# A change to a kernel

A Trainium2 kernel in raw Bass. Each change is traced through the code before it is run; then its result is given, and at the end why.

## The kernel

This version passes the check below. Parts that the changes do not touch are left out, as marked.

~~~python
from contextlib import ExitStack
import concourse.bass as bass
from concourse import mybir
F32 = mybir.dt.float32
F32R = mybir.dt.float32r
I32 = mybir.dt.int32
U32 = mybir.dt.uint32
ALU = mybir.AluOpType
ACT = mybir.ActivationFunctionType
AX_X = mybir.AxisListType.X
P = 128
BATCH, CTX = 16, 512
# ... lines 13 to 43 left out
ROUND_TILES = (3, 3, 3, 3, 3, 3, 3, 2)
ROUNDS = len(ROUND_TILES)
ROUND = max(ROUND_TILES)
TILES_BEFORE = [sum(ROUND_TILES[:n]) for n in range(ROUNDS + 1)]
# ... lines 48 to 60 left out
LATE_Z = 9
# ... lines 62 to 109 left out
def build(nc, x0, x1, wt, pos, bias, wqkv, wagg, bagg, consts, ew, ei, w1, w2, z0, out):
    with ExitStack() as ctx:
# ... lines 112 to 125 left out
        hb = sb("hb", [P, 4, 2, P])
# ... lines 127 to 165 left out
        zs = sb("zs", [P, ROUND, ROW])
# ... lines 167 to 201 left out
        w1_now = sb("w1_now", [P, ROUND, FFN])
        w2_now = sb("w2_now", [P, ROUND, FC, P])
        hidT = sb("hidT", [P, ROUND, FC, P])
        zsT = sb("zsT", [P, ROUND, P])
        y_sb = sb("y_sb", [P, 2, ROUND, P])
# ... lines 207 to 236 left out
        eps_added, rstd_ready, hb_ready = sem("eps_added"), sem("rstd_ready"), sem("hb_ready")
# ... lines 238 to 248 left out
        agg_done, h1_ready = sem("agg_done"), sem("h1_ready")
# ... lines 250 to 265 left out
        def _(sp):
# ... lines 267 to 321 left out
            for c in range(BATCH + 1):
# ... lines 323 to 329 left out
                if 0 <= n < ROUNDS - 2:
# ... lines 331 to 341 left out
        def _(pool):
# ... lines 343 to 361 left out
            def keep_h(b):
                pool.wait_ge(z_ready, b * 2 + 2)
                if b > 3:
                    pool.wait_ge(h1_ready, b - 3)
                g.tensor_tensor(hb[:, b % 4], h_sb[:], bagg_sb[:].unsqueeze(1).to_broadcast([P, 2, P]),
                                ALU.add).then_inc(hb_ready, 1)
            def ffn_rstd(b):
                pool.wait_ge(mv2_ready, 2 * b + 2)
                g.tensor_tensor(var_eps2[:], mv2[:, :, 1], eps_t[:], ALU.add).then_inc(eps2_added, 1)
                pool.wait_ge(eps2_added, b + 1)
                g.tensor_tensor(rstd2[:], var_eps2[:], mhalf_t[:], ALU.pow).then_inc(rstd2_ready, 1)
            def two_rows(b):
                pool.wait_ge(z2_ready, 2 * b + 2)
                if b == 0:
                    pool.wait_ge(routed, 1)
                    pool.wait_ge(z_cleared, 16)
                    pool.wait_ge(pairs_ready, 1)
                z = z2[:, b % 2]
                g.tensor_copy(z[:, :, 1, 0:P], z[:, :, 0, 0:P]).then_inc(z2_twice, 1)
                ids = ids_t[:].rearrange("p (t b) k -> p t b k", t=2)
                g.tensor_copy(z[:, :, :, ID], ids[:, :, b, :]).then_inc(z2_twice, 1)
                weights = ew_sb[:].rearrange("p (t b) k -> p t b k", t=2)
                g.tensor_copy(z[:, :, :, WEIGHT], weights[:, :, b, :]).then_inc(z2_twice, 1)
                pool.wait_ge(z2_twice, 3 * b + 3)
            def scatter(b, t, k):
                n, col = ffn_rows(b, t), table(b, t) * TOP_K + k
                g.indirect_dma_start(
                    z_dram, bass.IndirectOffsetOnAxis(ap=slot_u[0:n, col:col + 1], axis=0),
                    z2[0:n, b % 2, t, k, :], None).then_inc(scattered[b % 2], 16)
            def first_scores(b, blk):
                pool.wait_ge(s1_done, 2 * b + blk + 1)
            def second_scores(b, blk):
                pool.wait_ge(s2_done, 2 * b + blk + 1)
            def scatter_y(n, i):
                if not (0 <= n < ROUNDS and i < ROUND_TILES[n]):
                    return
                if n == ROUNDS - 1:
                    pool.wait_ge(y_last, i + 1)
                else:
                    pool.wait_ge(y_ready, TILES_BEFORE[n] + i + 1)
                if i == 0:
                    pool.wait_ge(idx_ready, n + 1)
                if i:
                    pool.wait_ge(y_out[n % 2], 16 * (sum(ROUND_TILES[n % 2:n:2]) + i))
                elif n:
                    pool.wait_ge(y_out[(n - 1) % 2], 16 * sum(ROUND_TILES[(n - 1) % 2:n:2]))
                else:
                    pool.wait_ge(first_stored, 32 * FFN_B)
                at = TILES_BEFORE[n] + i
                g.indirect_dma_start(rows, bass.IndirectOffsetOnAxis(ap=idx_u[:, at:at + 1], axis=0),
                                     y_sb[:, n % 2, i, :], None, compute_op=ALU.add).then_inc(y_out[n % 2], 16)
            def fetch_w1(n, lo, hi):
                if not 0 <= n < ROUNDS:
                    return
                for i in range(lo, min(hi, ROUND_TILES[n])):
                    e = pool.value_load(te_i[0:1, TILES_BEFORE[n] + i:TILES_BEFORE[n] + i + 1],
                                        min_val=0, max_val=EXPERTS - 1)
                    if n:
                        pool.wait_ge(hid_done, TILES_BEFORE[n - 1] + i + 1)
                    g.tensor_copy(w1_now[:, i, :],
                                  w1_sb[:, bass.ds(e, 1), :].rearrange("p a f -> p (a f)")).then_inc(w1_ready, 1)
            def fetch_w2(n):
                if not 0 <= n < ROUNDS:
                    return
                for i in range(ROUND_TILES[n]):
                    e = pool.value_load(te_i[0:1, TILES_BEFORE[n] + i:TILES_BEFORE[n] + i + 1],
                                        min_val=0, max_val=EXPERTS - 1)
                    if n:
                        pool.wait_ge(y_done, n)
                    g.tensor_copy(w2_now[:, i].rearrange("p c d -> p (c d)"),
                                  w2_sb[:, bass.ds(e, 1), :, :].rearrange("p a c d -> p (a c d)")).then_inc(w2_ready, 1)
            for c in range(-2, BATCH):
                n, b = c - E0, c - 2
                if n == 0:
                    pool.wait_ge(w1_in, 16)
                    pool.wait_ge(tok_done, len(UNITS))
                    fetch_w1(0, 0, ROUND)
                paced = c < BATCH - 1
                if 0 <= b - 1 < FFN_B - 1:
                    first_scores(c, 0)
# ... lines 442 to 448 stand in the diff
                        first_scores(c, 1)
                    scatter(b, 0, 0)
                    if paced:
                        second_scores(c, 0)
                    scatter(b, 0, 1)
                    if b == FFN_B - 1:
                        scatter(b, 1, 0)
                if 0 < n <= ROUNDS and paced:
# ... lines 457 to 463 stand in the diff
                if c + 2 < BATCH:
                    stage1(c + 2)
# ... lines 466 to 478 stand in the diff
                if 0 <= c - 1 < FFN_B:
                    ffn_rstd(c - 1)
        @block.scalar
        def _(act):
            s = nc.scalar
            def h_copy(b):
                act.wait_ge(h_turned, b + 1)
                if b:
                    act.wait_ge(hb_ready, b)
                    act.wait_ge(z_ready, 2 * b)
                s.copy(h_sb[:], m_ps[:, 1, 0:2 * P].rearrange("p (t d) -> p t d", t=2)).then_inc(h_ready, 1)
            def zT_copy(b):
                act.wait_ge(z_turned, b + 1)
                s.copy(zT[:], m_ps[:, 2, 0:N]).then_inc(zT_ready, 1)
            def q_high(b):
                if b in DOUBLED:
                    act.wait_ge(q_d_ready, 2 * (b - DOUBLED[0]) + 2)
                else:
                    act.wait_ge(q_done, b + 1)
                s.copy(q_hi[:, b % 2, :, 0:N], q_src(b)).then_inc(q_hi_ready, 1)
            def k_high(b):
                act.wait_ge(k_done, b + 1)
                s.activation(k_a[:, b % 2, :, 0:N], m_ps[:, 1, 0:2 * N].rearrange("p (u n) -> p u n", u=2),
                             ACT.Copy, scale=c_sb[:, C_SGN:C_SGN + 1]).then_inc(k_hi_ready, 1)
            def exps(b, blk):
                n = TILE_N[blk]
                act.wait_ge(s2_done, 2 * b + blk + 1)
                for f in range(2):
                    s.activation(probs[0:n, blk, 2 * f:2 * f + 2].rearrange("p t u n -> p t (u n)"),
                                 s_ps[0:n, 2 * f:2 * f + 2, 0:2 * NE], ACT.Exp,
                                 scale=DH ** -0.5).then_inc(probs_ready, 1)
            def half_nmaxT_copy(b):
                act.wait_ge(max_placed, b + 1)
                s.copy(nmaxT[0:64], e_ps[0:64, 0:NE]).then_inc(max_half, 1)
            def o_raw_copy(b):
                act.wait_ge(pv_done, b + 1)
                if b:
                    act.wait_ge(o_tok_ready, b)
                s.copy(o_raw[:].rearrange("p r j i -> p r (j i)")[:, :, 0:N],
                       m_ps[:, 0, 0:2 * N].rearrange("p (r n) -> p r n", r=2)).then_inc(o_raw_ready, 1)
            def late_v_copy(b):
                act.wait_ge(v_done, b + 1)
                s.copy(v_aug[:, b % 2, :, :, 0:DH],
                       m_ps[:, 0, 0:2 * P].rearrange("p (t h d) -> p t h d", t=2, h=HEADS)).then_inc(v_ready, 1)
            def weigh_y(n):
                if not 0 <= n < ROUNDS - 1:
                    return
                act.wait_ge(y_done, n + 1)
                if n >= 2:
                    act.wait_ge(y_out[n % 2], 16 * sum(ROUND_TILES[n % 2:n:2]))
                act.wait_ge(slot_w_ready, n + 1)
                for i in range(ROUND_TILES[n]):
                    at = TILES_BEFORE[n] + i
                    s.activation(y_sb[:, n % 2, i, :], e_ps[:, i * P:(i + 1) * P], ACT.Copy,
                                 scale=slot_w[:, at:at + 1]).then_inc(y_ready, 1)
            def late_zsT_copy(n):
                if not 0 < n < ROUNDS:
                    return
                m = ROUND_TILES[n]
                act.wait_ge(zs_turned, n + 1)
                s.copy(zsT[:, 0:m, :].rearrange("p i s -> p (i s)"), e_ps[:, 0:m * P]).then_inc(zsT_ready, 1)
            def last_y(i):
                n, at = ROUNDS - 1, TILES_BEFORE[ROUNDS - 1] + i
                act.wait_ge(y_last_done, i + 1)
                if i == 0:
                    act.wait_ge(y_out[n % 2], 16 * sum(ROUND_TILES[n % 2:n:2]))
                    act.wait_ge(slot_w_ready, n + 1)
                s.activation(y_sb[:, n % 2, i, :], e_ps[:, i * P:(i + 1) * P], ACT.Copy,
                             scale=slot_w[:, at:at + 1]).then_inc(y_last, 1)
            def last_exps(b):
                act.wait_ge(w1_ready, N_TILES)
                for i, (banks, f, blk) in enumerate(zip(SECOND, (0, 0, 1, 1), (0, 1, 0, 1))):
                    n = TILE_N[blk]
                    if i == 2:
                        o_raw_copy(b - 1)
                    act.wait_ge(s2_done, 2 * b + i + 1)
                    s.activation(last_probs[0:n, blk, 2 * f:2 * f + 2].rearrange("p t u n -> p t (u n)"),
                                 pair_of(banks)[0:n, :, 0:2 * NE], ACT.Exp, scale=DH ** -0.5).then_inc(probs_ready, 1)
            def gelu(n, i):
                if not (0 <= n < ROUNDS and i < ROUND_TILES[n]):
# ... lines 559 to 597 left out
            for c in range(-2, BATCH):
                n = c - E0
                experts = 0 <= n < ROUNDS
# ... lines 601 to 605 left out
                if 0 <= c + 1 < LATE_Z:
# ... lines 607 to 614 left out
                if LATE_Z <= c + 1 < BATCH:
# ... lines 616 to 638 left out
                if n == ROUNDS - 1:
# ... lines 640 to 644 left out
                if n == ROUNDS - 1:
# ... lines 646 to 651 left out
        def _(dve):
# ... lines 653 to 744 left out
            def late_h_copy(b):
                dve.wait_ge(h_turned, b + 1)
                dve.wait_ge(hb_ready, b)
# ... lines 748 to 768 left out
                dve.wait_ge(k_hi_ready, b + 1)
                unit = c_sb[:, C_SEL:C_UP].rearrange("p (u n) -> p u n", u=2)[:, :, 0:1]
                v.scalar_tensor_tensor(out=k_b[:, b % 2, :, 0:N], in0=k_a[:, b % 2, :, 0:N].bitcast(F32),
                                       scalar=c_sb[:, C_UP:C_UP + 1], in1=unit.to_broadcast([P, 2, N]),
                                       op0=ALU.mult, op1=ALU.add).then_inc(k_b_ready, 1)
            def k_low(b):
                dve.wait_ge(k_hi_ready, b + 1)
                v.scalar_tensor_tensor(out=k_a[:, b % 2, :, 0:N],
                                       in0=m_ps[:, 1, 0:2 * N].rearrange("p (u n) -> p u n", u=2),
                                       scalar=c_sb[:, C_LOW:C_LOW + 1], in1=k_a[:, b % 2, :, 0:N].bitcast(F32),
                                       op0=ALU.mult, op1=ALU.add).then_inc(k_ready, 1)
            def v_copy(b):
                dve.wait_ge(v_done, b + 1)
                if b < 2:
                    dve.wait_ge(pads_set, 2)
                v.tensor_copy(v_aug[:, b % 2, :, :, 0:DH],
                              m_ps[:, 0, 0:2 * P].rearrange("p (t h d) -> p t h d", t=2, h=HEADS)).then_inc(v_ready, 1)
            def maxima(b, blk):
                n = TILE_N[blk]
                dve.wait_ge(s1_done, 2 * b + blk + 1)
                for f in range(2):
                    src = s_ps[0:n, 2 * f:2 * f + 2, 0:2 * NE].rearrange("p t (u n) -> p t u n", u=2)[:, :, :, 0:N]
                    v.tensor_reduce(nmax[0:n, blk, 2 * f:2 * f + 2, DH:DH + 2], src, AX_X, ALU.max,
                                    negate=True).then_inc(max_ready, 1)
            def last_maxima(b):
                for i, (banks, f, blk) in enumerate(zip(FIRSTS, (0, 0, 1, 1), (0, 1, 0, 1))):
                    n = TILE_N[blk]
                    dve.wait_ge(s1_done, 2 * b + i + 1)
                    src = pair_of(banks)[0:n, :, 0:2 * NE].rearrange("p t (u n) -> p t u n", u=2)[:, :, :, 0:N]
                    v.tensor_reduce(nmax[0:n, blk, 2 * f:2 * f + 2, DH:DH + 2], src, AX_X, ALU.max,
                                    negate=True).then_inc(max_ready, 1)
            def take_max(b):
                dve.wait_ge(max_placed, b + 1)
                v.scalar_tensor_tensor(out=q_lo[:, b % 2, :, 0:N], in0=q_lo[:, b % 2, :, 0:N].bitcast(F32),
                                       scalar=c_sb[:, C_UP:C_UP + 1],
                                       in1=m_ps[:, 2, 0:N].unsqueeze(1).to_broadcast([P, 2, N]),
                                       op0=ALU.mult, op1=ALU.add).then_inc(max_in, 1)
            def nmaxT_copy(b):
                dve.wait_ge(max_placed, b + 2)
                v.tensor_copy(nmaxT[64:P], e_ps[64:P, 0:NE]).then_inc(nmaxT_ready, 1)
            def turn(b):
                dve.wait_ge(o_raw_ready, b + 1)
                v.transpose(o_tok[:].rearrange("p r j i -> p (r j i)"),
                            o_raw[:].rearrange("p r j i -> p (r j i)")).then_inc(o_tok_ready, 1)
            def norm(b):
                dve.wait_ge(o_tok_ready, b + 1)
                v.reciprocal(rden[:], o_tok[:, :, :, DH]).then_inc(rden_ready, 1)
                dve.wait_ge(rden_ready, b + 1)
                v.tensor_tensor(o_sb[:].rearrange("p j r d -> p r j d"), o_tok[:, :, :, 0:DH],
                                rden[:].unsqueeze(3).to_broadcast([P, 2, NB, DH]), ALU.mult).then_inc(o_ready, 1)
                dve.wait_ge(o_ready, b + 1)
                if b:
                    dve.wait_ge(agg_done, b)
                v.transpose(o_T[:], o_sb[:].rearrange("p j r d -> p (j r d)")).then_inc(oT_ready, 1)
            def residual(b):
                dve.wait_ge(agg_done, b + 1)
                dve.wait_ge(hb_ready, b + 1)
                if b < FFN_B:
                    dst = h1k[:, b]
                else:
                    dst = h1[:, b % 2]
                    if b - 2 >= FFN_B:
                        dve.wait_ge(stored[b % 2], 32 * ((b - FFN_B) // 2))
                src = e_ps[:, 2 * P:4 * P] if b == BATCH - 2 else m_ps[:, 2, 0:2 * P]
                v.tensor_tensor(dst, src.rearrange("p (t d) -> p t d", t=2), hb[:, b % 4], ALU.add).then_inc(h1_ready, 1)
            def last_pads(b):
                dve.wait_ge(o_raw_ready, b)
                dve.wait_ge(probs_ready, 4 * b + 1)
                v.memset(m_ps[:, 0:2, N:32 * NB], 1.0).then_inc(pads_set, 1)
            def last_norm(b):
                for r in range(2):
                    dve.wait_ge(pv_done, b + 1 + r)
                    v.transpose(o_tok[:, r].rearrange("p j i -> p (j i)"), m_ps[:, r, 0:32 * NB]).then_inc(o_tok_ready, 1)
                    dve.wait_ge(o_tok_ready, b + 1 + r)
                    v.reciprocal(rden[:, r], o_tok[:, r, :, DH]).then_inc(rden_ready, 1)
                    dve.wait_ge(rden_ready, b + 1 + r)
                    v.tensor_tensor(o_sb[:, :, r, :], o_tok[:, r, :, 0:DH],
                                    rden[:, r].unsqueeze(2).to_broadcast([P, NB, DH]), ALU.mult).then_inc(o_ready, 1)
                dve.wait_ge(o_ready, b + 2)
                dve.wait_ge(agg_done, b)
                v.transpose(o_T[:], o_sb[:].rearrange("p j r d -> p (j r d)")).then_inc(oT_ready, 1)
            def last_residual(b):
                dve.wait_ge(stored[b % 2], 32 * ((b - FFN_B) // 2))
                for t in range(2):
                    n = TILE_N[t]
                    dve.wait_ge(agg_done, b + 1 + t)
                    v.tensor_tensor(h1[0:n, b % 2, t, :], s_ps[0:n, t, 0:P], hb[0:n, b % 4, t, :],
                                    ALU.add).then_inc(h1_ready, 1)
            def ffn_stats(b):
                dve.wait_ge(h1_ready, b + 1)
                for t in range(2):
                    v.bn_stats(stats2[:, t, :], h1k[:, b, t, :]).then_inc(stats2_ready, 1)
                dve.wait_ge(stats2_ready, 2 * b + 2)
                for t in range(2):
                    v.bn_aggr(mv2[:, t, :], stats2[:, t, :]).then_inc(mv2_ready, 1)
            def ffn_z(b):
                dve.wait_ge(rstd2_ready, b + 1)
                if b >= 2:
                    dve.wait_ge(scattered[b % 2], 16 * TOP_K * 2 * (b // 2))
                for t in range(2):
                    v.tensor_scalar(z2[:, b % 2, t, 0, 0:P], h1k[:, b, t, :], mv2[:, t, 0:1], rstd2[:, t:t + 1],
                                    ALU.subtract, ALU.mult).then_inc(z2_ready, 1)
            def zsT_evac(n):
                if not 0 <= n < ROUNDS:
                    return
                m = ROUND_TILES[n]
                dve.wait_ge(zs_turned, n + 1)
                v.tensor_copy(zsT[:, 0:m, :].rearrange("p i s -> p (i s)"), e_ps[:, 0:m * P]).then_inc(zsT_ready, 1)
            def slots_of(n):
                if not 0 <= n < ROUNDS:
                    return
                m = ROUND_TILES[n]
                v.tensor_copy(slot_w[:, TILES_BEFORE[n]:TILES_BEFORE[n + 1]], zs[:, 0:m, WEIGHT]).then_inc(slot_w_ready, 1)
                v.tensor_scalar(idx_u[:, TILES_BEFORE[n]:TILES_BEFORE[n + 1]], zs[:, 0:m, ID], c_sb[:, C_FREE:C_FREE + 1], None,
                                ALU.min).then_inc(idx_ready, 1)
            lo_x(0)
            lo_x(1)
            lo_w(0)
            lo_w(1)
            lo_x(2)
            lo_x(3)
            lo_w(2)
            lo_w(3)
            lo_x(4)
            lo_x(5)
            lo_w(4)
            lo_w(5)
            lo_w(6)
            lo_w(7)
            prepare_comb()
            hT_evac(0)
            prepare_consts()
            route_onehot()
            hT_evac(1)
            route_ahead()
            route_tiles()
            hT_evac(2)
            for c in range(-2, BATCH + 1):
                n = c - E0
                if (c - 1, 1) in UNIT_ENDS:
                    hT_evac(UNIT_ENDS[(c - 1, 1)])
                if c == BATCH - 1:
                    last_maxima(c)
                elif 0 <= c < BATCH:
                    maxima(c, 0)
                if c == 0:
                    v_copy(0)
                    lo_x(7)
                if 0 <= c - 2 < FFN_B:
                    ffn_z(c - 2)
                if n == 0:
                    zsT_evac(0)
                    slots_of(0)
                if c + 1 >= LATE_Z and c + 1 < BATCH:
                    ln_z(c + 1)
                if 0 <= c < BATCH - 1:
                    maxima(c, 1)
                if c == BATCH:
                    last_norm(c - 1)
                    residual(c - 2)
                    last_residual(c - 1)
                    continue
                if c == BATCH - 1:
                    nmaxT_copy(c)
                elif c >= 0:
                    take_max(c)
# ... lines 935 to 965 left out
                if c + 2 < min(LATE_Z, BATCH):
# ... lines 967 to 983 left out
        def _(pe):
# ... lines 985 to 1033 left out
            def h_turn(b):
# ... lines 1035 to 1038 left out
                if 0 <= n < ROUNDS:
# ... lines 1040 to 1213 left out
            def zs_turn(n):
                if not 0 <= n < ROUNDS:
# ... lines 1216 to 1225 left out
            def hidden(n, i):
                if not (0 <= n < ROUNDS and i < ROUND_TILES[n]):
# ... lines 1228 to 1241 left out
            def down(n, lo, hi):
                if not 0 <= n < ROUNDS:
                    return
                for i in range(lo, min(hi, ROUND_TILES[n])):
                    pe.wait_ge(w2_ready, TILES_BEFORE[n] + i + 1)
                    if i == 0:
                        pe.wait_ge(hidT_ready, TILES_BEFORE[n + 1])
                        pe.wait_ge(zsT_ready, min(n + 2, ROUNDS))
                    elif n == ROUNDS - 1:
# ... lines 1251 to 1255 left out
                    if n == ROUNDS - 1:
# ... lines 1257 to 1278 left out
            def last_cycle(b):
                s1_pair(b, 0)
                s1_pair(b, 1)
                down(ROUNDS - 1, 1, ROUND)
# ... lines 1283 to 1302 left out
            for c in range(-2, BATCH):
# ... lines 1304 to 1311 left out
                if ahead1 and c + 1 < LATE_Z:
# ... lines 1313 to 1320 left out
                if ahead1 and c + 1 >= LATE_Z:
# ... lines 1322 to 1348 left out
                down(n, 0, 1 if n == ROUNDS - 1 else 2)
# ... lines 1350 to 1355 left out
                if n < ROUNDS - 1:
                    down(n, 2, ROUND)
# ... lines 1358 to 1424 left out
~~~

## The check

Each version is built for the chip and then run in the instruction-level simulator with its race detector on. The run must end, and the outputs must be finite and agree with the reference within bounds. A version can fail by a data race, a semaphore race, a deadlock, NaN or inf, wrong values, a read of memory that it has not written, or a refusal by the build. The simulator fills memory that was never written with NaN and refuses most reads of bytes that still belong to an earlier tile. The race detector takes semaphore waits and drains, with what follows from them, as order. Queue order serves between TensorE's matmuls and transposes, except in the row-tile case below; on another engine it does not order a compute instruction's write after an earlier compute instruction's read, whatever the distance. It also counts as data races, when nothing orders them, two engines on one PSUM bank and 32-partition quadrant, reads included; two matmuls from different row tiles of one tiling mode into one bank and quadrant; and two Pool instructions in which different Q7 cores both read or both write the same 16 partitions, the cores being counted from each operand's start partition. A wait on an engine's compute instruction covers its earlier compute instructions. Most reads of SBUF or PSUM bytes last written under another tensor's name are refused, padding included.

## Change 1, to the kernel above

~~~diff
--- before.py
+++ after.py
@@ -442,7 +442,14 @@
                     scatter(b - 1, 1, 1)
                 if n == 0:
                     pool.wait_ge(w2_in, 16)
+                if n > 0:
+                    fetch_w1(n, 2, ROUND)
                 fetch_w2(n)
+                if LATE_Z <= c + 1 < BATCH:
+                    keep_h(c + 1)
+                if n >= 0:
+                    fetch_w1(n + 1, 0, 1)
+                scatter_y(n - 2, 2)
                 if 0 <= b < FFN_B:
                     two_rows(b)
                     if paced:
@@ -457,7 +464,7 @@
                     first_scores(c, 1)
                 scatter_y(n - 1, 0)
                 if n >= 0:
-                    fetch_w1(n + 1, 0, 2)
+                    fetch_w1(n + 1, 1, 2)
                 if 0 < n <= ROUNDS and paced:
                     second_scores(c, 0)
                 scatter_y(n - 1, 1)
@@ -466,13 +473,8 @@
                 if b == FFN_B - 1:
                     second_scores(c, 1)
                     scatter(b, 1, 1)
-                if c + 2 < BATCH:
+                if c + 2 < LATE_Z:
                     keep_h(c + 2)
-                if n >= 0:
-                    fetch_w1(n + 1, 2, ROUND)
-                if 0 < n <= ROUNDS and paced:
-                    second_scores(c, 1)
-                scatter_y(n - 1, 2)
                 if 0 <= b < FFN_B - 1:
                     second_scores(c, 1)
                     scatter(b, 1, 0)
~~~

### Trace

1. Diff by hunk.
- Hunk 1 (Pool, early in cycle c): adds `fetch_w1(n, 2, ROUND)` for n > 0 before `fetch_w2(n)`. After it come `keep_h(c + 1)` for c+1 in 9..15, `fetch_w1(n + 1, 0, 1)` and `scatter_y(n - 2, 2)`. Buffers: `w1_now`, `hb`, `y_sb`, `rows`. Semaphores: `w1_ready`, `hid_done`, `hb_ready`, `z_ready`, `h1_ready`, `y_ready`, `y_out`.
- Hunk 2: the later fetch shrinks from tiles 0..1 to tile 1.
- Hunk 3: `keep_h(c + 2)` is limited to c+2 < 9. The end-of-cycle `fetch_w1(n + 1, 2, ROUND)`, one `second_scores(c, 1)` wait and `scatter_y(n - 1, 2)` go.

2. `E0` is not printed. `scatter_y(7, ...)` must be issued inside the Pool loop, whose last printed call is `ffn_rstd`. That needs n-1 = 7 at c <= 15, so E0 <= 7. PE calls `down(n, 0, 1 if n == ROUNDS - 1 else 2)` and then `down(ROUNDS - 1, 1, ROUND)` in `last_cycle`, which fits n = 7 at c = 14. E0 = 7 is taken, with n = 8 at c = 15.

3. Is each w1 tile still fetched once and in order?
- c=7, n=0: `fetch_w1(0,0,3)` gives `w1_ready` 1..3. Then round 1 tile 0 gives 4 and tile 1 gives 5.
- c=8, n=1: round 1 tile 2 gives 6, then round 2 tiles 0 and 1 give 7 and 8.
- c=11, n=4: round 4 tile 2 gives 15, then round 5 tiles 0 and 1 give 16 and 17.
- c=13, n=6: round 6 tile 2 gives 21, then round 7 tiles 0 and 1 give 22 and 23.
- c=14: `range(2, min(3, 2))` is empty, and round 8 returns.
The total is 23 = N_TILES, which `act.wait_ge(w1_ready, N_TILES)` expects. The sequence of increments is unchanged, so no wait is met by a different tile.

4. Could a w1 slot be overwritten while `hidden` reads it? `pool.wait_ge(hid_done, TILES_BEFORE[n - 1] + i + 1)` stands inside the fetch. For round 1 tile 0 it is 1, for round 1 tile 2 it is 3, and for round 7 tile 1 it is 20. Each names the previous reader of that slot, so moving the call costs no protection.

5. Is every `keep_h` present and ordered? Early: c = -2..6 gives b = 0..8. Late: c = 8..14 gives b = 9..15. None is missing or doubled. At c=7 neither fires, and `hb_ready` stays at 9 until c=8. The next consumer, `late_h_copy(9)`, waits for 9, which is already there. `late_h_copy(10)` waits for 10, given by `keep_h(9)` at c=8. Residual(8), at cycle 9 or so, waits for 9.

6. Does the later `keep_h` starve `stage1`? At c=8 `stage1(10)` plausibly needs h of sample 10, hence `late_h_copy(10)` and `hb_ready` 10. `keep_h(9)` now stands earlier in the same Pool cycle, before `stage1(c + 2)`. At c=7 `stage1(9)` needs only `hb_ready` 9 from c=6. At c=13 `keep_h(14)` precedes `stage1(15)`. In turn `keep_h(9)` needs `z_ready` 20. That comes from `ln_z(9)` on DVE in cycle 8, whose rstd `stage1(9)` gave in cycle 7. The chain runs forward.

7. `hb` reuse: for b=9 the slot is 1, last read by `residual(5)`. `pool.wait_ge(h1_ready, 6)` covers residuals 0..5. For b=15 the wait is 12, covering residual 11, slot 3. The read of `h_sb` is closed by `pool.wait_ge(z_ready, b * 2 + 2)`, and the next write of it by `dve.wait_ge(hb_ready, b)`.

8. `keep_h(c+1)` now stands behind `fetch_w1(n,2)` and `fetch_w2(n)`. Can those wait on something that needs it? `fetch_w2(n)` waits for `y_done` n, that is `down(n-1)`, which PE issues in cycle c-1. At c=8: `y_done` 1 from `down(0)` in cycle 7. At c=14: 7 from `down(6)` in cycle 13. `down(n-1)` needs `zsT_ready` n+1, `hidT_ready` and w2 of n-1, none from `keep_h(c+1)`. Moreover `ln_z(c+1)`, which feeds it, runs on DVE after `maxima(c, 0)`, so after PE scores of cycle c. No back edge appears in printed code.

9. Hidden(n,2) in PE cycle c now waits for a fetch at the head of Pool cycle c. Formerly that fetch stood behind `keep_h(c+1)`, which waits on DVE's `ln_z` of cycle c. The new place asks for less, so it cannot come later than before for that reason. What precedes it is `scatter_y(n-2, 1)` and `stage1(c+1)` of cycle c-1, as before.

10. Is `fetch_w1(n+1,0,1)` ahead of `scatter_y(n-2,2)` a cycle? The fetch waits for `hidden(n,0)`. The scatter frees `y_sb[:, n % 2]` for `weigh_y(n)`, which comes after `down(n)` and so after all of `hidden(n, *)`. If `hidden(n,0)` needs `e_ps` or ACT progress through `weigh_y(n-1)`, that one waits for round n-3. The third tile of round n-3 is issued in Pool cycle c-1. With n=3, c=10: `weigh_y(2)` needs `y_out[0]` at 48. `scatter_y(0,2)` was issued at c=9. Nothing closes a loop. The bodies of `hidden` and the ACT loop are partly left out, and their order is not seen.

11. Scatter sequence and counts.
- Round 0: tiles 0 and 1 at c=8, tile 2 at c=9 before `scatter_y(1,0)`. The i=2 wait is 16*(0+2)=32 on `y_out[0]`. `scatter_y(1,0)` waits for `y_out[0]` at 16*3=48.
- Round 6: tile 2 at c=15, waiting `y_ready` 21 and `y_out[0]` at 16*(9+2)=176. Then `scatter_y(7,0)` waits for 192.
- Round 7 has two tiles, so the removed i=2 call was empty there.
Accumulates into `rows` stay serialized by the completion semaphore, which the Trainium skill's DMA page requires of accumulating DMAs. `last_y(0)` needs `y_out[1]` at 144, given by `scatter_y(5,2)` early in c=14, before any scatter of round 7. `idx_ready` was waited at i=0 of the same round.

12. Did the removed `second_scores(c, 1)` protect memory? It waits for `s2_done` only, and Pool touches no PSUM. Of the writes that follow, `w1_now`, `w2_now` and `hb` carry the waits of steps 4, 7 and `y_done`, and the scatters carry `y_ready`, those of round 7 `y_last`. It only paced the queue.

13. Legality and Q7 cores: operands are unchanged and start at partition 0, so each core keeps its own 16 partitions. The neighbouring Pool copies write different tensors or different slots of one. No new name or allocation arises.

14. Weighing: data, counts and orders hold on the printed lines. The riskiest move is `keep_h(c + 1)` behind `fetch_w2(n)`, closed by `pool.wait_ge(y_done, n)` being met by PE's previous cycle, and by `pool.wait_ge(h1_ready, b - 3)` for the slot. The remaining doubt is a deadlock through unseen ACT or PE order. The forecast is a pass.

Verdict before the run: it passes the check (chance of passing: 87 in 100).

### Result

The version failed with a data race.

~~~text
RaceCondition: Single-core race (core 0)
READ(hb) without proper synchronization with prior op WRITE(hb) which is Pool instruction #173, but this READ is only synchronized with Pool instructions through #172.
Prior Instruction I-1294 :  PL TensorTensor wait:S[h1_ready]>=12 out=[dt.float32@hb_set+768:[[1024, 128], [1, 256]]] in=[dt.float32@h_sb_set:[[256, 128], [1, 256]], dt.float32@bagg_sb_set:[[128, 128], [0, 2], [1, 128]]] op=AluOpType.add  update:S[hb_ready]++1
Current Instruction I-2619 : DVE TensorTensor wait:S[agg_done]>=16 out=[dt.float32@h1_set+256:[[512, 128], [1, 128]]] in=[dt.float32@s_ps_set:[[2048, 128], [1, 128]], dt.float32@hb_set+768:[[1024, 128], [1, 128]]] op=AluOpType.add  update:S[h1_ready]++1
~~~

## Trying a fix

DVE reads `hb` at offset 768, slot 3, into `h1` at offset 256: this is `last_residual(15)` at t = 0, which waits for `agg_done` 16. The unordered write is Pool's `keep_h(15)`, which waits for `h1_ready` 12 and raises `hb_ready` to 16. `residual` waits for `hb_ready`, `last_residual` does not, and `residual(14)` asks only for 15. With `E0` likely 7, the old `keep_h(c + 2)` ran at c = 13, before `fetch_w2(7)`; the `w2_ready` wait in `down` likely carried it to DVE through `agg_done`. The added `keep_h(c + 1)` runs at c = 14, behind that fetch, so this cover ends one instruction short. A repair must order the read after count 16. A wait at the reader does so and keeps the move; the other printed readers and `late_h_copy` already wait.

~~~diff
--- before.py
+++ after.py
@@ -851,4 +851,5 @@
                 v.transpose(o_T[:], o_sb[:].rearrange("p j r d -> p (j r d)")).then_inc(oT_ready, 1)
             def last_residual(b):
+                dve.wait_ge(hb_ready, b + 1)
                 dve.wait_ge(stored[b % 2], 32 * ((b - FFN_B) // 2))
                 for t in range(2):
~~~

`dve.wait_ge(hb_ready, 16)` covers both reads of slot 3, and sixteen `keep_h` calls supply exactly that count. `keep_h(15)` needs `z_ready` 32 and `h1_ready` 12, both raised before `last_residual(15)` in DVE order, so no loop is likely. No storage is added. The remaining risk is another order that the late `keep_h` or the moved scatters used to supply in left-out code; it is smaller than the support for this cause. Chance of passing: 88 in 100.

The patched version passed the check.

The run confirms that the `hb_ready` wait in `last_residual` closes the race and that the patched version meets no other fault in the check; it was not run on a chip. It does not test the guess that the printed `w2_ready` wait once carried the order, through PE lines that are left out. The patch cures the fault: DVE waits for the producer of the value it reads. The moved calls all stay, and no other printed reader of `hb` needs mending.

## Why change 1 failed

The rule comes from the check: semaphore waits and drains, with what follows from them, are the order between two engines. Before the change, the read was likely protected by `pe.wait_ge(w2_ready, TILES_BEFORE[n] + i + 1)` in `down`, since a wait on a Pool compute instruction covers the earlier compute instructions. The same waits run on a chip, where it is not shown that the order is missing too; the Trainium skill's architecture page calls unsynchronised concurrent access a real hazard. Whether the late PE chain leaves Pool enough time in practice is not run.

The trace in hindsight. Steps 5 and 7 missed the fault. Step 5 tested consumers that carry their own wait, `late_h_copy` and residual(8), and did not follow samples 9 to 15 to their last reader. Step 7 closed slot 3 for b=15 only as a write after an old read, through `pool.wait_ge(h1_ready, b - 3)`, and never asked who reads the new value. That reader, `last_residual`, is printed, and setting it beside `residual` would have shown that sample 15 lived on an indirect order.

Step 8 put `keep_h(c+1)` behind `fetch_w2(n)` but looked only for a deadlock. It did not ask which readers relied on `w2_ready` coming after `keep_h`. Step 14 then named this very move the riskiest and closed it with the `y_done` wait and the slot-reuse wait, neither of which orders the new value before its reader. Its claim that data and orders hold on the printed lines is false. The counts in step 11 recount correctly. The patched version leaves the move in place and adds the missing wait at the reader.

To carry over. When a producer is moved later on its queue, list every reader of its output, special last-iteration variants included. For any reader without a direct wait, find the chain of waits that carried the order. It may start at the producer itself or at a later compute instruction of its queue; in the second case, check that the producer still precedes that instruction.
